# A change to a kernel

A Trainium2 kernel in Tile for eight cores. Each change is traced through the code before it is run; then its result is given, and at the end why.

## The inputs

From the reference program:

~~~python
kernel_name = 'mk_xattn_ffn_d2_seqx_r8_4420fe'
~~~

The reference program's inputs, by name, type and shape, before any split over the cores:

~~~text
x: bfloat16 [2, 256, 512]
ctx_4096: bfloat16 [2, 512, 512]
L0_xattn_x1_scale: bfloat16 [1]
L0_xattn_x1_zp: bfloat16 [1]
L0_xattn_x2_scale: bfloat16 [1]
L0_xattn_x2_zp: bfloat16 [1]
L0_ffn_c1_w: bfloat16 [16, 512]
L0_ffn_c2_w: bfloat16 [1792, 16]
L0_ffn_w1: bfloat16 [1792, 512]
L0_ffn_w2t: bfloat16 [1792, 512]
L1_xattn_Wq: bfloat16 [512, 4096]
L1_xattn_bq: bfloat16 [4096]
L1_xattn_Wkv: bfloat16 [512, 2048]
L1_xattn_bkv: bfloat16 [2048]
L1_xattn_Wo: bfloat16 [4096, 512]
L1_xattn_bo: bfloat16 [512]
L1_ffn_route_w: bfloat16 [8, 512]
L1_ffn_A: bfloat16 [8, 16, 512]
L1_ffn_Bw: bfloat16 [8, 512, 16]
~~~

## The kernel

This version passes the check below.

~~~python
import numpy as np
import concourse.bass as bass
from concourse import mybir
from concourse.masks import make_identity
F32 = mybir.dt.float32
F16 = mybir.dt.float16
BF16 = mybir.dt.bfloat16
ALU = mybir.AluOpType
ACTF = mybir.ActivationFunctionType
AX = mybir.AxisListType
MAGIC = 12582912.0
EPS = 1e-5
RSQ = ACTF.Abs_reciprocal_sqrt
GROUPS = [list(range(8))]
def input_shard_spec():
    eight = ("core_a", "core_b", "hbm")
    return {
        "x": ("core_a", ("core_b", "hbm"), None),
        "L1_xattn_Wq": (None, eight),
        "L1_xattn_bq": (eight,),
    }
def kernel(tc, ins, outs):
    nc = tc.nc
    out = outs[0]
    with (
        tc.sbuf_pool(name="w", bufs=1) as wp,
        tc.sbuf_pool(name="a", bufs=1) as ap_,
        tc.sbuf_pool(name="r", bufs=3) as rp,
        tc.psum_pool(name="ps", bufs=1) as pp,
    ):
        with tc.manual_schedule():
            last = body(tc, nc, ins, wp, ap_, rp, pp)
        full = out[:, :, :].rearrange("b s n -> (b s) n").rearrange("(r p) n -> p r n", p=64)
        for i, eng in enumerate((nc.sync, nc.scalar)):
            eng.dma_start(out=full[:, :, i * 256 : (i + 1) * 256], in_=last[i][:])
def body(tc, nc, ins, wp, ap_, rp, pp):
    def mm_bank(shape=(128, 512), dt=F32, name="mm"):
        return pp.tile(list(shape), dt, name=name, tag="mm", bufs=4)
    def pt_bank(shape, dt, name="pt"):
        return pp.tile(list(shape), dt, name=name, tag="pt", bufs=2)
    def o_bank(shape, dt=F32, name="o"):
        return pp.tile(list(shape), dt, name=name, tag="o", bufs=1)
    def sb(shape, dt, name):
        return ap_.tile(list(shape), dt, name=name)
    x = ins["x"]
    ctx = ins["ctx_4096"]
    sc = sb([128, 4], BF16, "sc")
    xn = sb([64, 512], BF16, "xn")
    nc.sync.dma_start(out=xn[:], in_=x[0])
    def load_scalar(eng, i, nme):
        eng.dma_start(
            out=sc[:, i : i + 1],
            in_=ins["L0_xattn_" + nme][:].rearrange("(o f) -> o f", o=1).to_broadcast([128, 1]),
        )
    load_scalar(nc.scalar, 0, "x1_scale")
    load_scalar(nc.scalar, 2, "x2_scale")
    load_scalar(nc.gpsimd, 1, "x1_zp")
    load_scalar(nc.gpsimd, 3, "x2_zp")
    c1d = sb([32, 512], BF16, "c1d")
    nc.vector.memset(c1d[:], 0.0)
    nc.scalar.dma_start(out=c1d[0:16], in_=ins["L0_ffn_c1_w"][:, :])
    wz = sb([128, 512], F16, "wz")
    nc.vector.memset(wz[:], 0.0)
    dum = o_bank([128, 512], F32, "dum")
    def keep_warm(n):
        for _ in range(n):
            nc.tensor.matmul(dum[:], lhsT=wz[:, 0:128], rhs=wz[:], start=True, stop=True)
    TA, TB = (0, 3), (3, 7)
    w2src = ins["L0_ffn_w2t"][:, :].rearrange("(h t p) n -> p h t n", p=128, h=2)
    w2 = {}
    for pc, (t0, t1) in enumerate((TA, TB)):
        for h in range(2):
            w2[pc, h] = wp.tile([128, t1 - t0, 512], BF16, name=f"w2_{pc}{h}")
    def load_w2(pc, h):
        t0, t1 = (TA, TB)[pc]
        nc.sync.dma_start(out=w2[pc, h][:], in_=w2src[:, h, t0:t1, :])
    load_w2(0, 0)
    pid = nc.sync.partition_id()
    bsel = pid // 4
    ctxn = sb([128, 4, 512], BF16, "ctxn")
    ctxT = [wp.tile([128, 4, 512], BF16, name=f"ctxT{i}") for i in range(2)]
    nc.sync.dma_start(out=ctxn[:], in_=ctx[bass.ds(bsel, 1)].rearrange("b (k p) n -> p (b k) n", p=128))
    c2n = sb([128, 14, 16], BF16, "c2n")
    nc.sync.dma_start(out=c2n[:], in_=ins["L0_ffn_c2_w"][:, :].rearrange("(p t) r -> p t r", t=14))
    w1T = wp.tile([128, 4, 1792], BF16, name="w1T")
    nc.sync.dma_start_transpose(out=w1T[:], in_=ins["L0_ffn_w1"][:, :])
    for pc, h in ((1, 0), (1, 1), (0, 1)):
        load_w2(pc, h)
    wk = wp.tile([128, 4, 128], BF16, name="wk")
    wv = wp.tile([128, 4, 128], BF16, name="wv")
    wkv = ins["L1_xattn_Wkv"][:, :].rearrange("(k p) n -> p k n", p=128)
    nc.sync.dma_start(out=wk[:], in_=wkv[:, :, bass.ds(pid * 128, 128)])
    ctxo = sb([128, 4, 512], BF16, "ctxo")
    nc.sync.dma_start(out=ctxo[:], in_=ctx[bass.ds(1 - bsel, 1)].rearrange("b (k p) n -> p (b k) n", p=128))
    nc.sync.dma_start(out=wv[:], in_=wkv[:, :, bass.ds(pid * 128 + 1024, 128)])
    bkv = ins["L1_xattn_bkv"]
    bk = sb([128, 1], BF16, "bk")
    bv = sb([128, 1], BF16, "bv")
    bq = sb([128, 4], BF16, "bq")
    bo = sb([128, 4], BF16, "bo")
    wq = [wp.tile([128, 4, 256], BF16, name=f"wq{i}") for i in range(2)]
    wqsrc = ins["L1_xattn_Wq"][:, :].rearrange("(k p) n -> p k n", p=128)
    with nc.allow_non_contiguous_dma(reason="small bias columns"):
        nc.sync.dma_start(out=bk[:], in_=bkv[bass.ds(pid * 128, 128)].rearrange("(p o) -> p o", o=1))
        nc.sync.dma_start(out=bv[:], in_=bkv[bass.ds(pid * 128 + 1024, 128)].rearrange("(p o) -> p o", o=1))
        nc.sync.dma_start(out=bq[:], in_=ins["L1_xattn_bq"][:].rearrange("(h p) -> p h", p=128))
    nc.sync.dma_start(out=wq[0][:], in_=wqsrc[:, :, 0:256])
    apid = nc.scalar.partition_id()
    absel = apid // 4
    vpid = nc.vector.partition_id()
    vbsel = vpid // 4
    ones16 = sb([128, 128], F16, "ones16")
    nc.vector.memset(ones16[:], 1.0 / 512.0)
    mhalf = sb([64, 1], F32, "mhalf")
    nc.vector.memset(mhalf[:], -0.5)
    epst = sb([128, 1], F32, "epst")
    nc.vector.memset(epst[:], EPS)
    warm = sb([128, 1], F32, "warm")
    nc.scalar.activation(warm[:], epst[:], RSQ)
    id16 = sb([128, 128], F16, "id16")
    make_identity(nc, id16[:])
    idb = sb([128, 128], BF16, "idb")
    make_identity(nc, idb[:])
    st = sb([64, 6], F32, "st")
    nc.vector.bn_stats(st[:], xn[:])
    mv = sb([64, 2], F32, "mv")
    nc.vector.bn_aggr(mv[:], st[:])
    rs1 = sb([64, 1], F32, "rs1")
    nc.vector.tensor_scalar(mv[:, 1:2], mv[:, 1:2], EPS, None, ALU.add)
    nc.gpsimd.tensor_tensor(rs1[:], mv[:, 1:2], mhalf[:], ALU.pow)
    c2d = sb([128, 14, 64], BF16, "c2d")
    nc.gpsimd.memset(c2d[:], 0.0)
    nc.gpsimd.tensor_copy(c2d[:, :, 0:16], c2n[:])
    nc.gpsimd.tensor_copy(c2d[:, :, 32:48], c2n[:])
    scf = sb([128, 2], F32, "scf")
    nc.vector.tensor_copy(scf[:], sc[:, 0:2])
    s1, z1 = scf[:, 0:1], scf[:, 1:2]
    is1 = sb([128, 1], F32, "is1")
    nc.vector.reciprocal(is1[:], s1)
    u1 = sb([64, 512], F32, "u1")
    nc.vector.tensor_scalar(u1[:], xn[:], mv[:, 0:1], rs1[:], ALU.subtract, ALU.mult)
    scf2 = sb([128, 2], F32, "scf2")
    nc.vector.tensor_copy(scf2[:], sc[:, 2:4])
    s2, z2 = scf2[:, 0:1], scf2[:, 1:2]
    is2 = sb([128, 1], F32, "is2")
    nc.vector.reciprocal(is2[:], s2)
    nz2 = sb([128, 128], F16, "nz2")
    nc.vector.tensor_scalar(nz2[:], ones16[:], z2, -512.0, ALU.mult, ALU.mult)
    s12 = sb([128, 1], F32, "s12")
    nc.vector.tensor_mul(s12[:], s1, s2)
    nc.vector.tensor_scalar(u1[:], u1[:], is1[0:64], z1[0:64], ALU.mult, ALU.add)
    nc.vector.tensor_scalar(u1[:], u1[:], MAGIC, MAGIC, ALU.add, ALU.max)
    q1n = sb([64, 512], F16, "q1n")
    nc.vector.tensor_scalar(q1n[:], u1[:], MAGIC + 255.0, MAGIC, ALU.min, ALU.subtract)
    keep_warm(3)
    xps = pt_bank([128, 4, 64], BF16, "xps")
    for k in range(4):
        nc.tensor.transpose(xps[:, k, :], xn[:, k * 128 : (k + 1) * 128], idb[0:64, 0:64])
    xT = sb([128, 4, 64], BF16, "xT")
    nc.scalar.copy(xT[:], xps[:])
    keep_warm(6)
    c1j = sb([32, 512], F32, "c1j")
    c1m = sb([32, 1], F32, "c1m")
    nc.scalar.activation(c1j[:], c1d[:], ACTF.Identity, scale=-1.0 / 512.0, accum_out=c1m[:])
    c1hl = sb([32, 2, 512], F16, "c1hl")
    u2 = [sb([128, 512], F32, f"u2_{k}") for k in range(4)]
    q2 = [sb([128, 512], F16, f"q2_{k}") for k in range(4)]
    nc.scalar.activation(c1j[:], c1d[:], ACTF.Identity, bias=c1m[:])
    nc.gpsimd.tensor_copy(c1hl[:, 0], c1j[:])
    nc.gpsimd.tensor_sub(c1hl[:, 1], c1j[:], c1hl[:, 0])
    for k in range(3):
        nc.scalar.activation(u2[k][:], ctxn[:, k], ACTF.Relu, bias=z2, scale=is2[:])
    nc.vector.tensor_scalar(u2[3][:], ctxn[:, 3], is2[:], z2, ALU.mult, ALU.add)
    q1ps = pt_bank([128, 4, 64], F16, "q1ps")
    for k in range(4):
        nc.tensor.transpose(q1ps[:, k, :], q1n[:, k * 128 : (k + 1) * 128], id16[0:64, 0:64])
    q1T = sb([128, 4, 64], F16, "q1T")
    nc.vector.tensor_scalar(q1T[:], q1ps[:], z1, None, ALU.subtract)
    c2T = sb([64, 1792], BF16, "c2T")
    c2v = c2T[:].rearrange("r (p t) -> r t p", t=14)
    c2ps = []
    for h in range(2):
        ps = mm_bank([64, 7, 128], BF16, "c2ps")
        for t in range(7):
            nc.tensor.transpose(ps[:, t, :], c2d[:, 7 * h + t, :], idb[:])
        c2ps.append(ps)
    def ctx_transposes(kk, src):
        cps = pt_bank([128, 2, 512], BF16, "cps")
        for k in range(2):
            for c in range(4):
                nc.tensor.transpose(
                    cps[:, k, c * 128 : (c + 1) * 128],
                    src[:, c, (2 * kk + k) * 128 : (2 * kk + k + 1) * 128], idb[:],
                )
        return cps
    x1ps = mm_bank([128, 4, 64], F32, "x1ps")
    for n in range(4):
        for k in range(4):
            nc.tensor.matmul(
                x1ps[:, n, :], lhsT=nz2[:], rhs=q1T[:, k, :], start=(n == 0 and k == 0), stop=False,
                skip_group_check=True,
            )
    c1T = sb([128, 2, 4, 64], F16, "c1T")
    nmag = sb([128, 1], F32, "nmag")
    nc.gpsimd.memset(nmag[:], -MAGIC)
    def round_in(k):
        if k == 3:
            nc.vector.tensor_scalar(u2[k][:], u2[k][:], 0.0, 255.0, ALU.max, ALU.min)
        else:
            nc.vector.tensor_scalar(u2[k][:], u2[k][:], 255.0, MAGIC, ALU.min, ALU.add)
    def round_out(k):
        if k == 1:
            nc.scalar.activation(q2[k][:], u2[k][:], ACTF.Identity, bias=nmag[:])
        elif k == 3:
            nc.vector.tensor_scalar(q2[k][:], u2[k][:], MAGIC, MAGIC, ALU.add, ALU.subtract)
        else:
            nc.vector.tensor_scalar(q2[k][:], u2[k][:], MAGIC, None, ALU.subtract)
    round_in(0)
    round_in(3)
    round_in(1)
    round_out(0)
    round_out(1)
    round_in(2)
    round_out(3)
    round_out(2)
    c1ps = mm_bank([128, 2, 4, 32], F16, "c1ps")
    for k in (0, 1, 3, 2):
        if k == 1:
            for j in range(2):
                for kk in range(4):
                    nc.tensor.transpose(c1ps[:, j, kk, :], c1hl[:, j, kk * 128 : (kk + 1) * 128], id16[0:32, 0:32])
        for n in range(4):
            nc.tensor.matmul(
                x1ps[:, n, :], lhsT=q2[k][:, n * 128 : (n + 1) * 128], rhs=q1T[:, k, :],
                start=False, stop=(k == 2), skip_group_check=True,
            )
    cps = [ctx_transposes(0, ctxn)]
    keep_warm(1)
    nc.scalar.copy(
        c1T[:].rearrange("p j k (d s) -> p (j k) d s", d=2),
        c1ps[:].rearrange("p j k s -> p (j k) s").unsqueeze(2).to_broadcast([128, 8, 2, 32]),
    )
    for h in range(2):
        nc.scalar.copy(c2v[:, 7 * h : 7 * h + 7, :], c2ps[h][:])
    nc.scalar.copy(ctxT[0][:, 0:2, :], cps[0][:])
    x1T = sb([128, 4, 64], F32, "x1T")
    nc.vector.scalar_tensor_tensor(x1T[:], x1ps[:], s12[:], xT[:], ALU.mult, ALU.add)
    xall = sb([128, 8, 4, 64], F16, "xall")
    rec = [wp.tile([128, 8, 64], F16, name=f"rec{h}") for h in range(4)]
    oall = [wp.tile([64, 8, 256], BF16, name=f"oall{i}") for i in range(2)]
    shared = [xall[:], *[r[:] for r in rec], *[o[:] for o in oall]]
    x1h = sb([128, 4, 64], F16, "x1h")
    nc.vector.tensor_copy(x1h[:], x1T[:])
    x1l = sb([128, 4, 64], F16, "x1l")
    nc.vector.tensor_sub(x1l[:], x1T[:], x1h[:])
    rps = o_bank([64, 64], F32, "rps")
    mps = pp.tile([128, 64], F32, name="mps", tag="acc", bufs=1)
    for j, xx, first, last in ((0, x1h, True, False), (1, x1h, False, False), (None, x1h, True, False), (0, x1l, False, True), (None, x1l, False, True)):
        for k in range(4):
            dst, w = (mps, ones16[:]) if j is None else (rps, c1T[:, j, k, :])
            nc.tensor.matmul(dst[:], lhsT=w, rhs=xx[:, k, :], start=(first and k == 0), stop=(last and k == 3))
    cps.append(ctx_transposes(1, ctxn))
    R = sb([64, 64], F16, "R")
    nc.vector.tensor_copy(R[:], rps[:])
    nc.vector.tensor_sub(R[32:64], rps[32:64], R[32:64])
    x1c = sb([128, 4, 64], F16, "x1c")
    nc.vector.tensor_tensor(x1c[:], x1T[:], mps[:].unsqueeze(1).to_broadcast([128, 4, 64]), ALU.subtract)
    sq1 = sb([128, 4, 64], BF16, "sq1")
    nc.scalar.activation(sq1[:], x1c[:], ACTF.Square)
    nc.scalar.copy(ctxT[0][:, 2:4, :], cps[1][:])
    inter = []
    for pc, (t0, t1) in enumerate((TA, TB)):
        it = mm_bank([128, (t1 - t0) * 128], F32, f"inter{pc}")
        for h in range(2):
            nc.tensor.matmul(
                it[h * 64 : (h + 1) * 64, :], lhsT=R[:],
                rhs=c2T[:, h * 896 + t0 * 128 : h * 896 + t1 * 128], start=True, stop=True,
            )
        inter.append(it)
    masks, bmax = [], []
    for pc, it in enumerate(inter):
        nb = it.shape[1] // 32
        bm = sb([128, nb], F32, f"bmax{pc}")
        nc.vector.tensor_reduce(bm[:], it[:].rearrange("p (b s) -> p b s", s=32), AX.X, ALU.max)
        bmax.append(bm)
    for pc, it in enumerate(inter):
        nb = it.shape[1] // 32
        mask = sb([128, nb, 32], F16, f"mask{pc}")
        nc.vector.tensor_tensor(
            mask[:], it[:].rearrange("p (b s) -> p b s", s=32), bmax[pc][:].unsqueeze(2).to_broadcast([128, nb, 32]),
            ALU.is_equal,
        )
        masks.append(mask)
    mTs = {}
    def mask_transposes(pc):
        t0, t1 = (TA, TB)[pc]
        mflat = masks[pc][:].rearrange("p b s -> p (b s)")
        mT = pt_bank([128, t1 - t0, 128], F16, "mT")
        for t in range(t1 - t0):
            nc.tensor.transpose(mT[:, t, :], mflat[:, t * 128 : (t + 1) * 128], id16[:])
        mTs[pc] = mT
    hp = [mm_bank([128, 7, 64], F32, "hps") for h in range(2)]
    def h_tiles(h, t0, t1):
        for t in range(t0, t1):
            for k in range(4):
                c = (7 * h + t) * 128
                nc.tensor.matmul(
                    hp[h][:, t, :], lhsT=w1T[:, k, c : c + 128], rhs=x1c[:, k, :],
                    start=(k == 0), stop=(k == 3),
                )
    h_tiles(0, 0, 4)
    vps = o_bank([128, 64], F32, "vps")
    for k in range(4):
        nc.tensor.matmul(vps[:], lhsT=ones16[:], rhs=sq1[:, k, :], start=(k == 0), stop=(k == 3))
    rs2 = sb([128, 64], F32, "rs2")
    h_tiles(0, 4, 7)
    h_tiles(1, 0, 4)
    mask_transposes(0)
    h_tiles(1, 4, 7)
    mask_transposes(1)
    G, Hs = {}, {}
    for h in range(2):
        Hs[h] = sb([128, 7, 64], F16, f"Hs{h}")
        nc.scalar.activation(Hs[h][:], hp[h][:], ACTF.Relu)
        if h == 0:
            nc.scalar.activation(rs2[:], vps[:], RSQ, bias=epst[:])
        for pc in (h, 1 - h):
            t0, t1 = (TA, TB)[pc]
            g = sb([128, t1 - t0, 64], F16, f"G{pc}{h}")
            nc.vector.tensor_tensor(g[:], mTs[pc][:, :, h * 64 : (h + 1) * 64], Hs[h][:, t0:t1, :], ALU.mult)
            G[pc, h] = g
    fps = mm_bank([128, 4, 64], F32, "fps")
    for i, (pc, h) in enumerate(((0, 0), (1, 0), (1, 1), (0, 1))):
        nt = G[pc, h].shape[1]
        for t in range(nt):
            for n in range(4):
                nc.tensor.matmul(
                    fps[:, n, :], lhsT=w2[pc, h][:, t, n * 128 : (n + 1) * 128], rhs=G[pc, h][:, t, :],
                    start=(i == 0 and t == 0 and n == 0), stop=(i == 3 and t == nt - 1), skip_group_check=True,
                )
    with tc.collective(replica_groups=GROUPS, shared_outs=shared, sems=7) as cc:
        SCALE = 1.0 / float(np.sqrt(128.0))
        KT = wp.tile([128, 2, 512], F16, name="KT")
        V = wp.tile([128, 2, 4, 128], F16, name="V")
        bqs = sb([128, 4], F32, "bqs")
        def k_proj(i, kps=None, k0=0, k1=4):
            kps = kps or mm_bank(name="kps")
            for k in range(k0, k1):
                nc.tensor.matmul(kps[:], lhsT=wk[:, k, :], rhs=ctxT[i][:, k, :], start=(k == 0), stop=(k == 3))
            return kps
        def k_out(kps, bb):
            nc.scalar.activation(
                KT[:, bass.ds(bb, 1), :].rearrange("p b s -> p (b s)"), kps[:], ACTF.Identity, bias=bk[:]
            )
        def v_proj(i, vp=None, s0=0, s1=4):
            vp = vp or mm_bank([128, 4, 128], name="vp")
            for s in range(s0, s1):
                for k in range(4):
                    nc.tensor.matmul(
                        vp[:, s, :], lhsT=ctxT[i][:, k, s * 128 : (s + 1) * 128], rhs=wv[:, k, :],
                        start=(k == 0), stop=(k == 3),
                    )
            return vp
        def v_out(vp, bb):
            nc.vector.tensor_copy(
                V[:, bass.ds(bb, 1), :, :].rearrange("p b s d -> p (b s d)"), vp[:].rearrange("p s d -> p (s d)")
            )
        kps0 = k_proj(0, None, 0, 2)
        x2h = sb([128, 4, 64], F16, "x2h")
        f0 = sb([128, 4, 64], F32, "f0")
        nc.vector.tensor_tensor(f0[:], fps[:], rs2[:].unsqueeze(1).to_broadcast([128, 4, 64]), ALU.mult)
        nc.vector.tensor_add(x2h[:], f0[:], x1T[:])
        x2q = sb([128, 4, 64], BF16, "x2q")
        nc.scalar.activation(x2q[:], x2h[:], ACTF.Square)
        m3 = pp.tile([128, 64], F32, name="m3", tag="acc", bufs=1)[:]
        v3 = o_bank([128, 64], F32, "v3")[:]
        for k in range(4):
            nc.tensor.matmul(m3, lhsT=ones16[:], rhs=x2h[:, k, :], start=(k == 0), stop=(k == 3))
        k_proj(0, kps0, 2, 3)
        for k in range(4):
            nc.tensor.matmul(v3, lhsT=ones16[:], rhs=x2q[:, k, :], start=(k == 0), stop=(k == 3))
        k_proj(0, kps0, 3, 4)
        msq = sb([128, 64], F32, "msq")
        nc.scalar.activation(msq[:], m3, ACTF.Square)
        var3 = sb([128, 64], F32, "var3")
        nc.vector.tensor_sub(var3[:], v3, msq[:])
        x2c = sb([128, 4, 64], F32, "x2c")
        nc.vector.tensor_tensor(x2c[:], x2h[:], m3.unsqueeze(1).to_broadcast([128, 4, 64]), ALU.subtract)
        rs3 = sb([128, 64], F32, "rs3")
        nc.scalar.activation(rs3[:], var3[:], RSQ, bias=epst[:])
        xn3 = sb([128, 4, 64], F16, "xn3")
        nc.vector.tensor_tensor(xn3[:], x2c[:], rs3[:].unsqueeze(1).to_broadcast([128, 4, 64]), ALU.mult)
        inc = cc.remote_dma_broadcast_einops(xall[:], xn3[:], remote_sem=cc.sems[0], repeat="R p k t -> S p R k t")
        cc.wait_inc(cc.sems[0], inc, acquire=[xall[:]])
        cpo = [ctx_transposes(i, ctxo) for i in range(2)]
        nc.scalar.copy(ctxT[1][:, 0:2, :], cpo[0][:])
        nc.vector.tensor_copy(ctxT[1][:, 2:4, :], cpo[1][:])
        x2T = sb([128, 4, 64], F32, "x2T")
        nc.gpsimd.tensor_add(x2T[:], f0[:], x1T[:])
        vp0 = v_proj(0)
        nc.scalar.activation(warm[:], rs3[:, 0:1], ACTF.Exp)
        wosrc = ins["L1_xattn_Wo"][:, :].rearrange("(r g p) n -> g p r n", p=128, g=4)
        wo = [wp.tile([128, 8, 512], BF16, name=f"wo{h}") for h in range(4)]
        an = sb([128, 512], BF16, "an")
        rn = sb([8, 512], BF16, "rn")
        bwn = sb([128, 8, 64], BF16, "bwn")
        nc.gpsimd.memset(wq[1][0:1, 0, 0:1], 0.0)
        nc.sync.dma_start(out=wq[1][:], in_=wqsrc[:, :, 256:512])
        nc.sync.dma_start(out=an[:], in_=ins["L1_ffn_A"][:, :, :].rearrange("e r d -> (e r) d"))
        nc.sync.dma_start(out=rn[:], in_=ins["L1_ffn_route_w"][:, :])
        nc.sync.dma_start(out=wo[0][:], in_=wosrc[0])
        nc.sync.dma_start(out=wo[1][:], in_=wosrc[1])
        nc.sync.dma_start(
            out=bwn[:], in_=ins["L1_ffn_Bw"][:, :, :].rearrange("e (p t) r -> p e (t r)", t=4)
        )
        with nc.allow_non_contiguous_dma(reason="small bias columns"):
            nc.sync.dma_start(out=bo[:], in_=ins["L1_xattn_bo"][:].rearrange("(h p) -> p h", p=128))
        nc.sync.dma_start(out=wo[2][:], in_=wosrc[2])
        nc.sync.dma_start(out=wo[3][:], in_=wosrc[3])
        k_out(kps0, absel)
        nc.vector.tensor_scalar(bqs[:], bq[:], SCALE, None, ALU.mult)
        v_out(vp0, vbsel)
        kps1 = k_proj(1)
        k_out(kps1, 1 - absel)
        means = {}
        accs = []
        mone = sb([128, 1], F32, "mone")
        nc.vector.memset(mone[:], -1.0)
        incs, QT, OT, units, pairs = {}, {}, {}, {}, {}
        def q_proj(h, k0=0, k1=4):
            if h == 0:
                for b in range(2):
                    QT[h, b] = mm_bank([128, 256], name="qps")
                    for k in range(4):
                        nc.tensor.matmul(
                            QT[h, b][:], lhsT=wq[0][:, k, 0:128], rhs=xall[:, 4 * b : 4 * b + 4, k, :],
                            start=(k == 0), stop=(k == 3),
                        )
                return
            if k0 == 0:
                QT[h] = mm_bank([128, 8, 64], name="qps")
            qps = QT[h]
            for k in range(k0, k1):
                nc.tensor.matmul(
                    qps[:], lhsT=wq[h // 2][:, k, (h % 2) * 128 : (h % 2 + 1) * 128], rhs=xall[:, :, k, :],
                    start=(k == 0), stop=(k == 3),
                )
        def q_out(h):
            if h == 0:
                for b in range(2):
                    qb = rp.tile([128, 256], F16, name=f"QTs{b}", bufs=1)
                    if b == 0:
                        nc.vector.tensor_scalar(qb[:], QT[h, b][:], bq[:, h : h + 1], SCALE, ALU.add, ALU.mult)
                    else:
                        nc.scalar.activation(qb[:], QT[h, b][:], ACTF.Identity, bias=bqs[:, h : h + 1], scale=SCALE)
                    QT[h, b] = qb[:]
                return
            q = rp.tile([128, 512], F16, name="QT", bufs=2)
            src = QT[h][:].rearrange("p r t -> p (r t)")
            nc.scalar.activation(q[:], src, ACTF.Identity, bias=bqs[:, h : h + 1], scale=SCALE)
            for b in range(2):
                QT[h, b] = q[:, b * 256 : (b + 1) * 256]
        def where(u):
            return u // 4, (u // 2) % 2, u % 2
        def stage_s(u):
            h, b, qt = where(u)
            sps = mm_bank(name="sps")
            nc.tensor.matmul(sps[:], lhsT=QT[h, b][:, qt * 128 : (qt + 1) * 128], rhs=KT[:, b, :], start=True, stop=True)
            units[u] = sps
        def stage_m(u):
            sps = units[u]
            nm = rp.tile([128, 1], F32, name="nm", bufs=4)
            nc.vector.tensor_reduce(nm[:], sps[:], AX.X, ALU.max, negate=True)
            units[u] = (sps, nm)
        def stage_e(u):
            sps, nm = units[u]
            P = rp.tile([128, 512], F16, name="P", bufs=4)
            sm = rp.tile([128, 1], F32, name="sm", bufs=4)
            nc.scalar.activation(P[:], sps[:], ACTF.Exp, bias=nm[:], accum_out=sm[:])
            units[u] = (P, sm)
        def stage_r(u):
            P, sm = units[u]
            rs = rp.tile([128, 1], F32, name="rs", bufs=4)
            if u in POOL_R:
                nc.gpsimd.tensor_tensor(rs[:], sm[:], mone[:], ALU.pow)
            else:
                nc.vector.reciprocal(rs[:], sm[:])
            units[u] = (P, rs)
        def stage_n(u):
            P, rs = units[u]
            Pn = rp.tile([128, 512], F16, name="Pn", bufs=3)
            if u in POOL_N:
                nc.gpsimd.tensor_tensor(Pn[:], P[:], rs[:].to_broadcast([128, 512]), ALU.mult)
            else:
                nc.vector.tensor_scalar(Pn[:], P[:], rs[:], None, ALU.mult)
            units[u] = Pn
        POOL_N = (7, 9, 11, 13)
        POOL_R = POOL_N
        whole = {}
        def stage_t(u):
            h, b, qt = where(u)
            if qt == 0:
                ptp = pt_bank([128, 4, 256], F16, "ptp")
                pairs[h, b] = [ptp[:, m, :] for m in range(4)]
                whole[h, b] = ptp
            Pn = units[u]
            for m in range(4):
                nc.tensor.transpose(pairs[h, b][m][:, qt * 128 : (qt + 1) * 128], Pn[:, m * 128 : (m + 1) * 128], id16[:])
        def stage_c(h, b):
            pts = rp.tile([128, 4, 256], F16, name="pts", bufs=2)
            eng = nc.scalar.copy if b == 1 and h < 2 else nc.vector.tensor_copy
            eng(pts[:], whole[h, b][:])
            pairs[h, b] = [pts[:, m, :] for m in range(4)]
        def stage_o(h, b):
            pts = pairs[h, b]
            ops_ = o_bank([128, 256], name="ops")
            for m in range(4):
                nc.tensor.matmul(ops_[:], lhsT=V[:, b, m, :], rhs=pts[m], start=(m == 0), stop=(m == 3))
            pairs[h, b] = ops_
        def stage_w(h, b):
            ops_ = pairs[h, b]
            if b == 0:
                OT[h] = rp.tile([128, 8, 64], F16, name="OT", bufs=4)
            dst, src = OT[h][:, b * 4 : (b + 1) * 4, :], ops_[:].rearrange("p (r t) -> p r t", t=64)
            if b == 1:
                nc.scalar.activation(dst, src, ACTF.Identity, bias=bv[:])
            else:
                nc.vector.tensor_scalar(dst, src, bv[:], None, ALU.add)
            if b == 1:
                incs[h] = cc.remote_dma_broadcast_einops(
                    rec[h][:], OT[h][:], remote_sem=cc.sems[1 + h], rearrange="R p S t -> S p R t"
                )
        def wo_piece(h, r0, r1):
            if not accs:
                accs.append(pp.tile([128, 4, 64], F32, name="acc", tag="acc", bufs=1))
            acc = accs[0]
            if r0 == 0:
                cc.wait_inc(cc.sems[1 + h], incs[h], acquire=[rec[h][:]])
            for r in range(r0, r1):
                for n in range(4):
                    nc.tensor.matmul(
                        acc[:, n, :], lhsT=wo[h][:, r, n * 128 : (n + 1) * 128], rhs=rec[h][:, r, :],
                        start=(h == 0 and r == 0 and n == 0), stop=(h == 3 and r == 7), skip_group_check=True,
                    )
        art = sb([128, 4, 137], F16, "art")
        ac = sb([128, 512], F16, "ac")
        rc = sb([8, 512], F16, "rc")
        bwc = sb([128, 4, 128], BF16, "bwc")
        bwT = sb([128, 128, 4], BF16, "bwT")
        x2b = sb([128, 4, 64], F32, "x2b")
        def side_work(_):
            f = sb([8, 256], F32, "rf")
            nc.gpsimd.tensor_add(f[:], rn[:, 0:256], rn[:, 256:512])
            w = 128
            while w:
                nc.gpsimd.tensor_add(f[:, 0:w], f[:, 0:w], f[:, w : 2 * w])
                w //= 2
            m = sb([8, 1], F32, "rm")
            nc.gpsimd.tensor_scalar(m[:], f[:, 0:1], -1.0 / 512.0, None, ALU.mult)
            nc.gpsimd.tensor_tensor(ac[:], an[:], am[:].to_broadcast([128, 512]), ALU.add)
            nc.gpsimd.tensor_tensor(rc[:], rn[:], m[:].to_broadcast([8, 512]), ALU.add)
            nc.gpsimd.memset(art[:, :, 136:137], 1.0 / 512.0)
            nc.gpsimd.tensor_copy(
                bwc[:].rearrange("p t (e r) -> p t e r", r=16), bwn[:].rearrange("p e (t r) -> p t e r", r=16)
            )
            nc.gpsimd.tensor_tensor(x2b[:], x2T[:], bo[:].unsqueeze(2).to_broadcast([128, 4, 64]), ALU.add)
        ft = {}
        def ffn_transposes(u):
            if u in (3, 4, 5, 6):
                if u == 3:
                    ft[0] = pp.tile([128, 4, 136], F16, name="aps", tag="acc", bufs=1)
                aps, k = ft[0], u - 3
                nc.tensor.transpose(aps[:, k, 0:128], ac[:, k * 128 : (k + 1) * 128], id16[:])
                nc.tensor.transpose(aps[:, k, 128:136], rc[:, k * 128 : (k + 1) * 128], id16[0:8, 0:8])
            if u == 7:
                nc.scalar.copy(art[:, :, 0:136], ft[0][:])
            if u in (8, 9):
                if u == 8:
                    ft[1] = pp.tile([128, 4, 128], BF16, name="bps", tag="acc", bufs=1)
                for t in range(2 * (u - 8), 2 * (u - 7)):
                    nc.tensor.transpose(ft[1][:, t, :], bwc[:, t, :], idb[:])
            if u == 9:
                nc.scalar.copy(bwT[:].rearrange("p o t -> p t o"), ft[1][:])
        vp1 = pp.tile([128, 4, 128], F32, name="vp1", tag="acc", bufs=1)
        q_proj(0)
        q_out(0)
        am = sb([128, 1], F32, "am")
        anj = sb([128, 512], BF16, "anj")
        nc.scalar.activation(anj[:], an[:], ACTF.Identity, scale=-1.0 / 512.0, accum_out=am[:])
        stage_s(0)
        stage_s(1)
        stage_s(2)
        q_proj(1)
        side_work(0)
        stage_m(0)
        stage_m(1)
        stage_e(0)
        stage_r(0)
        stage_n(0)
        stage_e(1)
        stage_m(2)
        v_proj(1, vp1, 0, 1)
        stage_t(0)
        stage_r(1)
        stage_n(1)
        stage_s(3)
        v_proj(1, vp1, 1, 2)
        q_out(1)
        stage_e(2)
        stage_m(3)
        stage_t(1)
        stage_s(4)
        v_proj(1, vp1, 2, 3)
        for u in range(14):
            h, b, qt = where(u)
            if u > 1:
                stage_t(u)
            if 0 < u < 12:
                stage_s(u + 4)
            if u > 0:
                stage_e(u + 2)
                if u + 1 not in POOL_R:
                    stage_r(u + 1)
                if u + 3 < 16:
                    stage_m(u + 3)
                if u + 1 not in POOL_N:
                    stage_n(u + 1)
                if u + 2 in POOL_R:
                    stage_r(u + 2)
                    stage_n(u + 2)
            if u == 1:
                v_proj(1, vp1, 3, 4)
                nc.scalar.copy(
                    V[:, bass.ds(1 - absel, 1), :, :].rearrange("p b s d -> p (b s d)"),
                    vp1[:].rearrange("p s d -> p (s d)"),
                )
            if u == 13:
                stage_r(15)
                stage_n(15)
            if qt == 1:
                stage_c(h, b)
                if u > 1:
                    ph, pb, _ = where(u - 2)
                    stage_w(ph, pb)
            if qt == 0 and u > 0:
                ph, pb, _ = where(u - 1)
                stage_o(ph, pb)
            if 0 < u < 8 and u % 4 < 3:
                q_proj(u // 4 + 2, (0, 2, 3)[u % 4] if u > 3 else (0, 0, 2)[u % 4], (2, 3, 4)[u % 4] if u > 3 else (0, 2, 4)[u % 4])
            if u in (2, 6):
                q_out(u // 4 + 2)
            ffn_transposes(u)
            if u >= 10:
                for hr in range(3 * (u - 10), 3 * (u - 9)):
                    wo_piece(hr // 8, hr % 8, hr % 8 + 1)
        OT3 = rp.tile([128, 8, 64], F16, name="OT", bufs=4)
        tails, pls, opl = [], [], []
        for qt, parts in ((0, ((0, 4),)), (1, ((0, 2), (2, 4)))):
            for m0, m1 in parts:
                ptl = mm_bank([128, m1 - m0, 128], F16, "ptl")
                for m in range(m0, m1):
                    nc.tensor.transpose(ptl[:, m - m0, :], units[14 + qt][:, m * 128 : (m + 1) * 128], id16[:])
                pl = rp.tile([128, m1 - m0, 128], F16, name=f"pl{qt}{m0}", bufs=1)
                (nc.vector.tensor_copy if m0 == 0 and qt else nc.scalar.copy)(pl[:], ptl[:])
                pls += [pl[:, m, :] for m in range(m1 - m0)]
        stage_o(3, 0)
        for qt in range(2):
            ops_ = pt_bank([128, 128], F32, name="opl")
            for m in range(4):
                nc.tensor.matmul(ops_[:], lhsT=V[:, 1, m, :], rhs=pls[4 * qt + m], start=(m == 0), stop=(m == 3))
            opl.append(ops_)
        nc.vector.tensor_scalar(
            OT3[:, 0:4, :], pairs[3, 0][:].rearrange("p (r t) -> p r t", t=64), bv[:], None, ALU.add
        )
        for qt in range(2):
            nc.scalar.activation(
                OT3[:, 4 + 2 * qt : 6 + 2 * qt, :], opl[qt][:].rearrange("p (r t) -> p r t", t=64), ACTF.Identity, bias=bv[:]
            )
        incs[3] = cc.remote_dma_broadcast_einops(
            rec[3][:], OT3[:], remote_sem=cc.sems[4], rearrange="R p S t -> S p R t"
        )
        wo_piece(1, 4, 8)
        wo_piece(2, 0, 8)
        wo_piece(3, 0, 8)
        x3h = sb([128, 4, 64], F16, "x3h")
        nc.vector.tensor_add(x3h[:], accs[0][:], x2b[:])
        x3q = sb([128, 4, 64], BF16, "x3q")
        nc.scalar.activation(x3q[:], x3h[:], ACTF.Square)
        rps4 = mm_bank([64, 9], F32, "rps4")
        for k in range(4):
            nc.tensor.matmul(rps4[:], lhsT=x3h[:, k, :], rhs=art[:, k, 128:137], start=(k == 0), stop=(k == 3))
        hps4 = mm_bank([128, 64], F32, "hps4")
        for k in range(4):
            nc.tensor.matmul(hps4[:], lhsT=art[:, k, 0:128], rhs=x3h[:, k, :], start=(k == 0), stop=(k == 3))
        v4 = o_bank([64, 1], F32, "v4")
        for k in range(4):
            nc.tensor.matmul(v4[:], lhsT=x3q[:, k, :], rhs=ones16[:, 0:1], start=(k == 0), stop=(k == 3))
        x3ps = mm_bank([64, 512], F32, "x3ps")
        for k in range(4):
            nc.tensor.matmul(
                x3ps[:, k * 128 : (k + 1) * 128], lhsT=x3h[:, k, :], rhs=id16[:], start=True, stop=True
            )
        mx = sb([64, 1], F32, "mx")
        nc.vector.tensor_reduce(mx[:], rps4[:, 0:8], AX.X, ALU.max)
        hot = sb([64, 8, 16], F16, "hot")
        nc.vector.tensor_scalar(
            hot[:], rps4[:, 0:8].unsqueeze(2).to_broadcast([64, 8, 16]), mx[:], None, ALU.is_equal
        )
        hT = sb([128, 64], F32, "hT")
        nc.scalar.copy(hT[:], hps4[:])
        mq = sb([64, 1], F32, "mq")
        nc.scalar.activation(mq[:], rps4[:, 8:9], ACTF.Square)
        x3n = sb([64, 512], F32, "x3n")
        nc.scalar.copy(x3n[:], x3ps[:])
        whps = pt_bank([128, 64], F16, "whps")
        nc.tensor.transpose(whps[:], hot[:].rearrange("p e r -> p (e r)"), id16[0:64, 0:64])
        whT = sb([128, 64], F16, "whT")
        nc.vector.tensor_tensor(whT[:], whps[:], hT[:], ALU.mult)
        iv4 = sb([64, 1], F32, "iv4")
        nc.vector.scalar_tensor_tensor(iv4[:], v4[:], EPS, mq[:], ALU.add, ALU.subtract)
        nc.vector.reciprocal(iv4[:], iv4[:])
        nc.vector.tensor_mul(iv4[:], iv4[:], mx[:])
        bwf = bwT[:].rearrange("p o t -> p (o t)")
        fin = [mm_bank([64, 256], F32, f"fin{i}") for i in range(2)]
        for i in range(2):
            nc.tensor.matmul(fin[i][:], lhsT=whT[:], rhs=bwf[:, i * 256 : (i + 1) * 256], start=True, stop=True)
        for i in range(2):
            of = sb([64, 256], BF16, f"of{i}")
            nc.vector.scalar_tensor_tensor(
                of[:], fin[i][:], iv4[:], x3n[:, i * 256 : (i + 1) * 256], ALU.mult, ALU.add
            )
            inc = cc.remote_dma_broadcast_einops(
                oall[i][:], of[:], remote_sem=cc.sems[5 + i], repeat="R p f -> S p R f"
            )
            cc.wait_inc(cc.sems[5 + i], inc, acquire=[oall[i][:]])
    return oall
~~~

## The check

Each version is built for the chip and then run in the instruction-level simulator with its race detector on. The run must end, and the outputs must be finite and agree with the reference within bounds. A version can fail by a data race, a semaphore race, a deadlock, NaN or inf, wrong values, a read of memory that it has not written, or a refusal by the build. The simulator fills memory that was never written with NaN and refuses most reads of bytes that still belong to an earlier tile. Tile gives a tile its slot at its first write; tiles of one tag take their slots in the order in which the code first writes them, while other ready work may be reordered; a deadlock over slots is found when the kernel is built.

## Change 1, to the kernel above

~~~diff
--- before.py
+++ after.py
@@ -371,7 +371,7 @@
         nc.vector.tensor_tensor(f0[:], fps[:], rs2[:].unsqueeze(1).to_broadcast([128, 4, 64]), ALU.mult)
         nc.vector.tensor_add(x2h[:], f0[:], x1T[:])
         x2q = sb([128, 4, 64], BF16, "x2q")
-        nc.scalar.activation(x2q[:], x2h[:], ACTF.Square)
+        nc.vector.tensor_mul(x2q[:], x2h[:], x2h[:])
         m3 = pp.tile([128, 64], F32, name="m3", tag="acc", bufs=1)[:]
         v3 = o_bank([128, 64], F32, "v3")[:]
         for k in range(4):
@@ -379,7 +379,6 @@
         k_proj(0, kps0, 2, 3)
         for k in range(4):
             nc.tensor.matmul(v3, lhsT=ones16[:], rhs=x2q[:, k, :], start=(k == 0), stop=(k == 3))
-        k_proj(0, kps0, 3, 4)
         msq = sb([128, 64], F32, "msq")
         nc.scalar.activation(msq[:], m3, ACTF.Square)
         var3 = sb([128, 64], F32, "var3")
@@ -392,6 +391,7 @@
         nc.vector.tensor_tensor(xn3[:], x2c[:], rs3[:].unsqueeze(1).to_broadcast([128, 4, 64]), ALU.mult)
         inc = cc.remote_dma_broadcast_einops(xall[:], xn3[:], remote_sem=cc.sems[0], repeat="R p k t -> S p R k t")
         cc.wait_inc(cc.sems[0], inc, acquire=[xall[:]])
+        k_proj(0, kps0, 3, 4)
         cpo = [ctx_transposes(i, ctxo) for i in range(2)]
         nc.scalar.copy(ctxT[1][:, 0:2, :], cpo[0][:])
         nc.vector.tensor_copy(ctxT[1][:, 2:4, :], cpo[1][:])
@@ -424,8 +424,6 @@
         k_out(kps1, 1 - absel)
         means = {}
         accs = []
-        mone = sb([128, 1], F32, "mone")
-        nc.vector.memset(mone[:], -1.0)
         incs, QT, OT, units, pairs = {}, {}, {}, {}, {}
         def q_proj(h, k0=0, k1=4):
             if h == 0:
@@ -481,10 +479,7 @@
         def stage_r(u):
             P, sm = units[u]
             rs = rp.tile([128, 1], F32, name="rs", bufs=4)
-            if u in POOL_R:
-                nc.gpsimd.tensor_tensor(rs[:], sm[:], mone[:], ALU.pow)
-            else:
-                nc.vector.reciprocal(rs[:], sm[:])
+            nc.vector.reciprocal(rs[:], sm[:])
             units[u] = (P, rs)
         def stage_n(u):
             P, rs = units[u]
@@ -495,41 +490,34 @@
                 nc.vector.tensor_scalar(Pn[:], P[:], rs[:], None, ALU.mult)
             units[u] = Pn
         POOL_N = (7, 9, 11, 13)
-        POOL_R = POOL_N
-        whole = {}
+        pts, PT, ops = {}, {}, {}
         def stage_t(u):
+            PT[u] = pt_bank([128, 4, 128], F16, "ptp")
+            for m in range(4):
+                nc.tensor.transpose(PT[u][:, m, :], units[u][:, m * 128 : (m + 1) * 128], id16[:])
+        def stage_c(u):
+            pts[u] = rp.tile([128, 4, 128], F16, name="pts", bufs=4)
+            (nc.vector.tensor_copy if u % 2 else nc.scalar.copy)(pts[u][:], PT[u][:])
+        def stage_o(u):
             h, b, qt = where(u)
             if qt == 0:
-                ptp = pt_bank([128, 4, 256], F16, "ptp")
-                pairs[h, b] = [ptp[:, m, :] for m in range(4)]
-                whole[h, b] = ptp
-            Pn = units[u]
+                ops[h, b] = o_bank([128, 256], name="ops")
             for m in range(4):
-                nc.tensor.transpose(pairs[h, b][m][:, qt * 128 : (qt + 1) * 128], Pn[:, m * 128 : (m + 1) * 128], id16[:])
-        def stage_c(h, b):
-            pts = rp.tile([128, 4, 256], F16, name="pts", bufs=2)
-            eng = nc.scalar.copy if b == 1 and h < 2 else nc.vector.tensor_copy
-            eng(pts[:], whole[h, b][:])
-            pairs[h, b] = [pts[:, m, :] for m in range(4)]
-        def stage_o(h, b):
-            pts = pairs[h, b]
-            ops_ = o_bank([128, 256], name="ops")
-            for m in range(4):
-                nc.tensor.matmul(ops_[:], lhsT=V[:, b, m, :], rhs=pts[m], start=(m == 0), stop=(m == 3))
-            pairs[h, b] = ops_
+                nc.tensor.matmul(
+                    ops[h, b][:, qt * 128 : (qt + 1) * 128], lhsT=V[:, b, m, :], rhs=pts[u][:, m, :],
+                    start=(m == 0), stop=(m == 3),
+                )
         def stage_w(h, b):
-            ops_ = pairs[h, b]
             if b == 0:
                 OT[h] = rp.tile([128, 8, 64], F16, name="OT", bufs=4)
-            dst, src = OT[h][:, b * 4 : (b + 1) * 4, :], ops_[:].rearrange("p (r t) -> p r t", t=64)
+            dst, src = OT[h][:, b * 4 : (b + 1) * 4, :], ops[h, b][:].rearrange("p (r t) -> p r t", t=64)
+            nc.vector.tensor_scalar(dst, src, bv[:], None, ALU.add)
             if b == 1:
-                nc.scalar.activation(dst, src, ACTF.Identity, bias=bv[:])
-            else:
-                nc.vector.tensor_scalar(dst, src, bv[:], None, ALU.add)
-            if b == 1:
-                incs[h] = cc.remote_dma_broadcast_einops(
-                    rec[h][:], OT[h][:], remote_sem=cc.sems[1 + h], rearrange="R p S t -> S p R t"
-                )
+                send_heads(h)
+        def send_heads(h):
+            incs[h] = cc.remote_dma_broadcast_einops(
+                rec[h][:], OT[h][:], remote_sem=cc.sems[1 + h], rearrange="R p S t -> S p R t"
+            )
         def wo_piece(h, r0, r1):
             if not accs:
                 accs.append(pp.tile([128, 4, 64], F32, name="acc", tag="acc", bufs=1))
@@ -574,10 +562,9 @@
                 nc.tensor.transpose(aps[:, k, 128:136], rc[:, k * 128 : (k + 1) * 128], id16[0:8, 0:8])
             if u == 7:
                 nc.scalar.copy(art[:, :, 0:136], ft[0][:])
-            if u in (8, 9):
-                if u == 8:
-                    ft[1] = pp.tile([128, 4, 128], BF16, name="bps", tag="acc", bufs=1)
-                for t in range(2 * (u - 8), 2 * (u - 7)):
+            if u == 8:
+                ft[1] = mm_bank([128, 4, 128], BF16, "bps")
+                for t in range(4):
                     nc.tensor.transpose(ft[1][:, t, :], bwc[:, t, :], idb[:])
             if u == 9:
                 nc.scalar.copy(bwT[:].rearrange("p o t -> p t o"), ft[1][:])
@@ -594,92 +581,86 @@
         side_work(0)
         stage_m(0)
         stage_m(1)
+        stage_m(2)
         stage_e(0)
         stage_r(0)
         stage_n(0)
         stage_e(1)
-        stage_m(2)
+        stage_s(3)
         v_proj(1, vp1, 0, 1)
         stage_t(0)
+        q_out(1)
         stage_r(1)
+        stage_m(3)
         stage_n(1)
-        stage_s(3)
+        stage_e(2)
+        stage_c(0)
         v_proj(1, vp1, 1, 2)
-        q_out(1)
-        stage_e(2)
-        stage_m(3)
+        stage_s(4)
+        v_proj(1, vp1, 2, 4)
         stage_t(1)
-        stage_s(4)
-        v_proj(1, vp1, 2, 3)
-        for u in range(14):
+        for u in range(1, 14):
             h, b, qt = where(u)
             if u > 1:
                 stage_t(u)
-            if 0 < u < 12:
+            if u > 1:
+                stage_o(u - 1)
+            if u < 12:
                 stage_s(u + 4)
-            if u > 0:
-                stage_e(u + 2)
-                if u + 1 not in POOL_R:
-                    stage_r(u + 1)
-                if u + 3 < 16:
-                    stage_m(u + 3)
-                if u + 1 not in POOL_N:
-                    stage_n(u + 1)
-                if u + 2 in POOL_R:
-                    stage_r(u + 2)
-                    stage_n(u + 2)
+            stage_e(u + 2)
             if u == 1:
-                v_proj(1, vp1, 3, 4)
                 nc.scalar.copy(
                     V[:, bass.ds(1 - absel, 1), :, :].rearrange("p b s d -> p (b s d)"),
                     vp1[:].rearrange("p s d -> p (s d)"),
                 )
-            if u == 13:
-                stage_r(15)
-                stage_n(15)
-            if qt == 1:
-                stage_c(h, b)
-                if u > 1:
-                    ph, pb, _ = where(u - 2)
-                    stage_w(ph, pb)
-            if qt == 0 and u > 0:
+                stage_o(0)
+            if u in (3, 7):
+                q_out(u // 4 + 2)
+            if u + 1 not in POOL_N:
+                stage_r(u + 1)
+            if u + 3 < 16:
+                stage_m(u + 3)
+            if u + 1 not in POOL_N:
+                stage_n(u + 1)
+            if u + 2 in POOL_N:
+                stage_r(u + 2)
+                stage_n(u + 2)
+            stage_c(u)
+            if qt == 0:
                 ph, pb, _ = where(u - 1)
-                stage_o(ph, pb)
-            if 0 < u < 8 and u % 4 < 3:
+                stage_w(ph, pb)
+            if u < 8 and u % 4 < 3:
                 q_proj(u // 4 + 2, (0, 2, 3)[u % 4] if u > 3 else (0, 0, 2)[u % 4], (2, 3, 4)[u % 4] if u > 3 else (0, 2, 4)[u % 4])
-            if u in (2, 6):
-                q_out(u // 4 + 2)
             ffn_transposes(u)
-            if u >= 10:
-                for hr in range(3 * (u - 10), 3 * (u - 9)):
+            if u >= 9:
+                for hr in range(2 * (u - 9), 2 * (u - 8)):
                     wo_piece(hr // 8, hr % 8, hr % 8 + 1)
-        OT3 = rp.tile([128, 8, 64], F16, name="OT", bufs=4)
-        tails, pls, opl = [], [], []
-        for qt, parts in ((0, ((0, 4),)), (1, ((0, 2), (2, 4)))):
-            for m0, m1 in parts:
-                ptl = mm_bank([128, m1 - m0, 128], F16, "ptl")
-                for m in range(m0, m1):
-                    nc.tensor.transpose(ptl[:, m - m0, :], units[14 + qt][:, m * 128 : (m + 1) * 128], id16[:])
-                pl = rp.tile([128, m1 - m0, 128], F16, name=f"pl{qt}{m0}", bufs=1)
-                (nc.vector.tensor_copy if m0 == 0 and qt else nc.scalar.copy)(pl[:], ptl[:])
-                pls += [pl[:, m, :] for m in range(m1 - m0)]
-        stage_o(3, 0)
+        stage_r(15)
+        stage_n(15)
+        stage_t(14)
+        stage_o(13)
+        stage_c(14)
+        stage_w(3, 0)
+        tails, opl = [], []
+        for m0 in (0, 2):
+            ptl = mm_bank([128, 2, 128], F16, "ptl")
+            for m in range(m0, m0 + 2):
+                nc.tensor.transpose(ptl[:, m - m0, :], units[15][:, m * 128 : (m + 1) * 128], id16[:])
+            pl = rp.tile([128, 2, 128], F16, name=f"pl{m0}", bufs=1)
+            (nc.scalar.copy if m0 else nc.vector.tensor_copy)(pl[:], ptl[:])
+            tails += [pl[:, m, :] for m in range(2)]
         for qt in range(2):
-            ops_ = pt_bank([128, 128], F32, name="opl")
+            ops_ = mm_bank([128, 128], F32, "opl")
             for m in range(4):
-                nc.tensor.matmul(ops_[:], lhsT=V[:, 1, m, :], rhs=pls[4 * qt + m], start=(m == 0), stop=(m == 3))
+                rhs = tails[m] if qt else pts[14][:, m, :]
+                nc.tensor.matmul(ops_[:], lhsT=V[:, 1, m, :], rhs=rhs, start=(m == 0), stop=(m == 3))
             opl.append(ops_)
-        nc.vector.tensor_scalar(
-            OT3[:, 0:4, :], pairs[3, 0][:].rearrange("p (r t) -> p r t", t=64), bv[:], None, ALU.add
-        )
         for qt in range(2):
             nc.scalar.activation(
-                OT3[:, 4 + 2 * qt : 6 + 2 * qt, :], opl[qt][:].rearrange("p (r t) -> p r t", t=64), ACTF.Identity, bias=bv[:]
-            )
-        incs[3] = cc.remote_dma_broadcast_einops(
-            rec[3][:], OT3[:], remote_sem=cc.sems[4], rearrange="R p S t -> S p R t"
-        )
-        wo_piece(1, 4, 8)
+                OT[3][:, 4 + 2 * qt : 6 + 2 * qt, :], opl[qt][:].rearrange("p (r t) -> p r t", t=64), ACTF.Identity, bias=bv[:]
+            )
+        send_heads(3)
+        wo_piece(1, 2, 8)
         wo_piece(2, 0, 8)
         wo_piece(3, 0, 8)
         x3h = sb([128, 4, 64], F16, "x3h")
~~~

### Trace

1. The diff, hunk by hunk.
- `x2q` moves from a ScalarE Square to `nc.vector.tensor_mul`.
- The last piece of K projection, `k_proj(0, kps0, 3, 4)`, moves after the `cc.wait_inc` on `cc.sems[0]` (tag mm).
- `mone` and `POOL_R` go, and `stage_r` always uses VectorE.
- `stage_t`, `stage_c` and `stage_o` now work per unit: `PT[u]` (tag pt, 2 bufs), `pts[u]` (bufs 2 to 4, half size), `ops[h, b]` (tag o, 1 buf).
- `stage_w` is all VectorE, and `send_heads` is split out.
- `bps` moves from tag acc to tag mm.
- The prologue is reordered, the loop runs 1 to 13, and `wo_piece` starts at u=9 with two pieces per trip.
- The tail handles only unit 15 with two `ptl` tiles, uses mm for `opl`, and writes `OT[3]`.

2. `x2q`: `x2h` is F16 in SBUF and the result is BF16 in SBUF. Both inputs are the same tile, so both start in one quadrant. The writer of `x2h`, the preceding `tensor_add`, is on the same engine; Tile's data dependency supplies the wait. The reader is the v3 matmul group. The operands are legal and the values are the same square.

3. `kps0`: could moving k=3 after the receive wait leave a bank half accumulated, or block progress between cores? Its group starts in `k_proj(0, None, 0, 2)` and ends with `stop=(k == 3)`. The groups m3 and v3 are in other tags, so in other banks, and no `first_mm` lands in this one meanwhile. The reader `k_out(kps0, absel)` is still later. The broadcast of `xn3` depends on m3, v3 and `f0`, not on `kps0`, so every core can send even where TensorE waits. `vp0` and `kps1` take other mm slots, `fps` being released by the `f0` multiply.

4. Removed names. `mone` was read only in the deleted pow branch. The loop now names `POOL_N`. `whole`, `pairs` and `pls` have no remaining reader. `pts`, `PT` and `ops` are dictionaries created before their functions are called. `nc.vector.reciprocal(rs[:], sm[:])` has SBUF operands.

5. The mm tag in the prologue, four slots. After `q_proj(1)` the holders are s0, s1, s2 and q1. `stage_e(0)` and `stage_e(1)` precede `stage_s(3)`, so s3 has a slot. `q_out(1)` then frees q1 and `stage_e(2)` frees s2. `stage_s(4)` needs `QT[1, 0]`, which `q_out(1)` sets earlier. On entry to the loop only s3 and s4 are held.

6. First trips on mm.
- u=1: s5 joins; e(3) frees s3; `q_proj(2, 0, 2)` takes a slot. Held: s4, s5, q2.
- u=2: s6 makes four; e(4) frees s4; q2 is finished.
- u=3: s7 takes that slot, four held; e(5) frees s5 and `q_out(2)` frees q2.
- u=4: s8 reads `QT[2, 0]`, set at u=3; e(6) frees s6; q3 begins. Held: s7, s8, q3.

No tile's slot depends on a release that comes later in the code.

7. Middle and late trips on mm.
- u=5: s9 makes four, e(7) leaves three.
- u=6: s10 makes four, e(8) leaves q3, s9, s10.
- u=7: s11 makes four; e(9) and `q_out(3)` leave s10, s11.
- u=8: s12, then e(10), then `bps`: held s11, s12, bps.
- u=9: s13 makes four; e(11) frees s11 and the `bwT` copy frees `bps`.
- u=10 and 11: s14 and s15 bring three each.

At the tail e(14) and e(15) have emptied the tag, so two `ptl` and two `opl` are exactly four. `rps4` needs a `ptl` released, which its copy does before the `opl` matmuls read the copy.

8. The pt tag, two slots. `PT[0]` and `PT[1]` follow `cpo`, whose copies come earlier. `stage_t(2)` at u=2 needs `PT[0]` back: `stage_c(0)` is in the prologue. In general t(u) needs c(u-2), issued two trips earlier. t(14) needs c(12), and `whps` comes after c(14). There is no cycle here.

9. The o tag, one slot. Is `stage_w` always before the next tile's first matmul? o(0) at u=1 writes columns 0:128 and o(1) at u=2 writes 128:256. `stage_w(0, 0)` runs at u=2 with `where(1)`, and o(2) at u=3 opens the next tile. The last case: w(2,1) at u=12, o(12) at u=13, o(13) and w(3,0) after the loop, then `v4`. The second half's `first_mm` clears bits over the bank, but the Trainium skill's PSUM page states that data stays, and the first half adds nothing further. The halves are disjoint columns, so values survive.

10. V and `pts`. Could o(0) read V before the second batch is in? It is issued after the `V[:, bass.ds(1 - absel, 1), ...]` copy within `if u == 1`, and `v_out(vp0, vbsel)` wrote the other half. `v_proj` pieces 0:1, 1:2 and 2:4 cover all of `vp1`. `pts[u]` comes from c(u); o(u) is issued at trip u+1, except o(0), whose c(0) is in the prologue. `pts[14]` is written by c(14) before `opl`.

11. Softmax stages. e(u+2) at trip u needs m(u+2), issued at trip u-1; e(3) needs m(3) in the prologue. At u=5, r(6), n(6), then r(7), n(7) run, with e(7) earlier that trip; u=6 skips 7. r(15) and n(15) follow the loop. First writes of `rs` and `Pn` run 0, 1, 2, up to 15. `Pn` has three slots: n(7) at u=5 needs t(4), n(9) at u=7 needs t(6), n(15) needs t(12); all precede. The GpSimd n(u) reads SBUF only.

12. acc and `QT`. `vp1` is read at u=1, `aps` opens at u=3 and is copied at u=7, and `acc` opens at u=9. The first `wo_piece` has start set, covering 128 partitions of the bank. `QT` for h=3 at u=7 needs h=1's readers through s7, issued at u=3.

13. Heads and semaphores. Sends: head 0 at u=4, head 1 at u=8, head 2 at u=12, head 3 after both `opl` activations. Waits: head 0 at u=9, head 1 at u=13, the others after the tail. Each head keeps `cc.sems[1 + h]` and its own `rec[h]`, with one wait at `r0 == 0`. Pieces 0 to 9 fall in the loop, then `wo_piece(1, 2, 8)` continues without a second wait, so all 32 are covered once. `send_heads(3)` follows the writes of `OT[3]` columns 0:4 and 4:8; `OT` has four bufs for four heads.

14. The tail: `tails` holds m = 0 to 3 of unit 15, and unit 14 comes from `pts[14]`; `where(14)` is (3,1,0), so `V[:, 1]` and destination rows 4:6 and 6:8 agree. SBUF hardly changes: four 1 KiB `pts` replace two of 2 KiB.

15. Weighing. Each suspicion closed on a printed line. The riskiest new access is the single o slot filled in two halves by o(u), closed by `stage_w(ph, pb)` at each even trip ahead of the next `o_bank`; next is the full mm tag at u=9, closed by e(10) at u=8. The forecast is that this version should pass.

Verdict before the run: it passes the check (chance of passing: 90 in 100).

### Result

The version passed the check.

## Why change 1 passed

A near version read memory that it had not written, or went out of bounds:

~~~text
concourse.bass_interp.WorkerFailure: Worker process crashed during simulation: 5 (exit code 1), 6 (exit code 1), 7 (exit code 1), 8 (exit code 1)
Worker 5 raised RuntimeError: Attempt to read data for sbuf tensor V_545 (id: 87) accessed memory that's uninitialized
(The other workers' errors are in this exception's `raised`, and on stderr.)
~~~

From that version to this one (the hunks that bear on the fault; 4 others are left out):

~~~diff
--- before.py
+++ after.py
@@ -582,30 +582,39 @@
         stage_m(0)
         stage_m(1)
+        stage_m(2)
         stage_e(0)
         stage_r(0)
         stage_n(0)
         stage_e(1)
-        stage_m(2)
+        stage_s(3)
         v_proj(1, vp1, 0, 1)
         stage_t(0)
+        q_out(1)
         stage_r(1)
+        stage_m(3)
         stage_n(1)
-        stage_s(3)
+        stage_e(2)
+        stage_c(0)
         v_proj(1, vp1, 1, 2)
-        q_out(1)
-        stage_e(2)
-        stage_m(3)
-        stage_c(0)
+        stage_s(4)
+        v_proj(1, vp1, 2, 4)
         stage_t(1)
-        stage_s(4)
-        v_proj(1, vp1, 2, 3)
         for u in range(1, 14):
             h, b, qt = where(u)
             if u > 1:
                 stage_t(u)
-            stage_o(u - 1)
+            if u > 1:
+                stage_o(u - 1)
             if u < 12:
                 stage_s(u + 4)
             stage_e(u + 2)
+            if u == 1:
+                nc.scalar.copy(
+                    V[:, bass.ds(1 - absel, 1), :, :].rearrange("p b s d -> p (b s d)"),
+                    vp1[:].rearrange("p s d -> p (s d)"),
+                )
+                stage_o(0)
+            if u in (3, 7):
+                q_out(u // 4 + 2)
             if u + 1 not in POOL_N:
                 stage_r(u + 1)
@@ -617,10 +626,4 @@
                 stage_r(u + 2)
                 stage_n(u + 2)
-            if u == 1:
-                v_proj(1, vp1, 3, 4)
-                nc.scalar.copy(
-                    V[:, bass.ds(1 - absel, 1), :, :].rearrange("p b s d -> p (b s d)"),
-                    vp1[:].rearrange("p s d -> p (s d)"),
-                )
             stage_c(u)
             if qt == 0:
~~~

The weakest point is the first read of `V`. `stage_o(0)` multiplies by `V[:, 0, m, :]`. `v_out(vp0, vbsel)` fills only the core's own batch, and the other half comes from the ScalarE copy of `vp1` into `V[:, bass.ds(1 - absel, 1), :, :]`. With `absel = apid // 4`, cores 4 to 7 get `V[:, 0]` only from that copy.

In the near version, trip u=1 ran `stage_o(u - 1)` before the `if u == 1` block that held the last `v_proj` piece and the copy. Tile orders a read only after writes traced ahead of it, so no dependency could make that read wait. The message lists workers 5, 6, 7 and 8 as crashed and names a read of uninitialized `V_545` in worker 5; likely these are cores 4 to 7 counted from 1, for cores 0 to 3 already hold `V[:, 0]` from `v_out`.

Here `v_proj(1, vp1, 2, 4)` completes `vp1` in the prologue, `if u > 1` guards the ordinary `stage_o(u - 1)`, and `stage_o(0)` stands after the copy. The deciding rule, write traced before first read, comes from the code together with the message. The original kernel was protected because its first `stage_o` came at u=2, after the u=1 copy. The simulator's pass settles nothing about a chip.

The trace in hindsight. The forecast was right. Step 10 decided it: it sets `stage_o(0)` after the `V` copy, notes that `v_out` wrote the other half, and finds all four `vp1` pieces covered. Step 10 also has one false sentence: "`o(u)` is issued at trip u+1, except `o(0)`". o(0) is issued at trip 1, which is u+1; the exception is o(13), issued after the loop. The recounts of mm, pt, o and `Pn` slots hold, as does the count of 32 pieces, which 13 `wo_piece` calls cover (ten in the loop and three after it). Step 15 named the o slot as riskiest, while the near run broke on `V`. The pass settles the doubts about slots and the moved `k_proj` for the simulator.

To carry over. When a consumer is moved earlier in a software pipeline, check for each core's value of a runtime index such as `absel` that every half of the buffer it reads is written earlier in the traced code.
